# A change to a kernel

A Trainium2 kernel in raw Bass. Each change is traced through the code before it is run; then its result is given, and at the end why.

## The inputs

From the reference program:

~~~python
kernel_name = 'mk_seq_postln_d1_jaxref_r8_6c5482'
~~~

The reference program's inputs, by name, type and shape:

~~~text
L0_attn_x: float32 [32, 256, 128]
L0_attn_W_attn: float32 [384, 128]
L0_attn_W_proj: float32 [128, 128]
L0_attn_lora_attn_A: float32 [128, 64]
L0_attn_lora_attn_B: float32 [64, 384]
L0_attn_lora_proj_A: float32 [128, 64]
L0_attn_lora_proj_B: float32 [64, 128]
L0_attn_bn_gamma: float32 [384]
L0_attn_bn_beta: float32 [384]
L0_ffn_router_ln_scale: float32 [128]
L0_ffn_router_ln_bias: float32 [128]
L0_ffn_router_w: float32 [8, 128]
L0_ffn_router_b: float32 [8]
L0_ffn_expert_ln_scale: float32 [8, 128]
L0_ffn_expert_ln_bias: float32 [8, 128]
L0_ffn_w1: float32 [8, 512, 128]
L0_ffn_b1: float32 [8, 512]
L0_ffn_w2: float32 [8, 128, 512]
L0_ffn_b2: float32 [8, 128]
~~~

## The kernel

This version passes the check below. Parts that the changes do not touch are left out, as marked.

~~~python
from contextlib import ExitStack
import concourse.bass as bass
from concourse import mybir
F32 = mybir.dt.float32
BF16 = mybir.dt.bfloat16
F16 = mybir.dt.float16
I32 = mybir.dt.int32
U32 = mybir.dt.uint32
ALU = mybir.AluOpType
ACT = mybir.ActivationFunctionType
AXX = mybir.AxisListType.X
P = 128
MASKED = -1e30
EPS_BN = 1e-5
EPS_POST = 1e-5
EPS_FFN = 1e-6
RSQRT_GUESS = float(0x5F3759DF)
RSQRT_OPS = 14
class Progress:
    def __init__(self, eng, sem):
        self.eng, self.sem, self.base, self.n = eng, sem, 0, 0
    def did(self, ins):
        ins.then_inc(self.sem, 1)
        self.n += 1
    def settle(self):
        self.eng.wait_ge(self.sem, self.base + self.n)
def wait(eng, sem, value):
    if isinstance(value, int) and value <= 0:
        return
    eng.wait_ge(sem, value)
def run_steps(eng, step, total, unroll, front, back, progress=None, per_step=0):
    loops = (total - front - back) // unroll
    for k in range(front):
        step(k, k % unroll, k // unroll, k)
    if loops:
        start = progress.n if progress else 0
        with eng.Fori(0, loops) as i:
            if progress:
                progress.base = eng.snap(i * (unroll * per_step))
            for j in range(front, front + unroll):
                step(eng.snap(i * unroll + j), j % unroll, eng.snap(i + j // unroll), None)
            if progress:
                assert progress.n - start == unroll * per_step, (progress.n - start, unroll * per_step)
        if progress:
            progress.base, progress.n = 0, start + loops * unroll * per_step
    for k in range(front + loops * unroll, total):
        step(k, k % unroll, k // unroll, k)
def build(nc, x, w_attn, w_proj, la_a, la_b, lp_a, lp_b, gamma, beta, r_ls, r_lb, r_w, r_b,
          e_ls, e_lb, w1, b1, w2, b2, out):
    NB, T, C = x.shape
    E, H, _ = w1.shape
    R = la_a.shape[1]
    HC = H // P
    NTOK = NB * T
    NT = NTOK // P
# ... lines 56 to 65 stand in the diff
            return ctx.enter_context(nc.sbuf_tensor(name, shape, dt))
        def sem(name):
            return ctx.enter_context(nc.semaphore(name))
        bank = [ctx.enter_context(nc.psum_tensor(f"bank{i}", [P, 512], F32)) for i in range(8)]
        xT = sb("xT", [P, NTOK])
        x_all = sb("x_all", [P, NT, P])
# ... lines 72 to 74 left out
        oh_all = sb("oh_all", [P, NT, 2, E])
        pos_all = sb("pos_all", [P, NT, 2], I32)
        gates = sb("gates", [P, NT, 2])
        ypos = sb("ypos", [P, NT, 2], I32)
        late_used = [0]
        def late(shape):
            n, at = 1, late_used[0]
            for d in shape[1:]:
                n *= d
            late_used[0] += n
            assert late_used[0] <= NTOK
            names = "abcd"[:len(shape) - 1]
            return xT[:, at:at + n].rearrange(f"p ({' '.join(names)}) -> p {' '.join(names)}",
                                              **dict(zip(names, shape[1:])))
        ident = sb("ident", [P, P])
        ident_b = sb("ident_b", [P, P], BF16)
        mask_b = sb("mask_b", [P, P], BF16)
        before = sb("before", [P, P], F16)
        not_before = sb("not_before", [P, P], F16)
        ones_h = sb("ones_h", [P, P], F16)
        ones = sb("ones", [P, P])
        ones_b = sb("ones_b", [P, P], BF16)
# ... lines 97 to 103 stand in the diff
        CH, RING = 4, 4
        NCH = NT // CH
        xin = sb("xin", [P, RING, CH, 132])
        s_xin = [sem(f"s_xin{i}") for i in range(RING)]
        s_t1, s_cp1 = sem("s_t1"), sem("s_cp1")
        s_ev = [sem("s_ev_act"), sem("s_ev_dve")]
# ... lines 110 to 139 left out
        RW = sb("RW", [P, E])
# ... lines 141 to 146 left out
        s_w = [sem("s_w0"), sem("s_w1")]
        s_w1t, s_w2t, s_w1c, s_w2c, s_lbc, s_w1f, s_w1o = [sem(n) for n in (
            "s_w1t", "s_w2t", "s_w1c", "s_w2c", "s_lbc", "s_w1f", "s_w1o")]
        U = 4
# ... lines 151 to 160 left out
        rr_all = sb("rr_all", [P, NB, 2, TPB])
# ... lines 162 to 165 left out
        m_sum = sb("m_sum", [P, 2, TPB, E], F16)
        base_h = sb("base_h", [P, TPB, E], F16)
        ohr = sb("ohr", [P, TPB, 2, E])
        pos_i = sb("pos_i", [P, U, TPB, 2], I32)
        (s_xts, s_z, s_v, s_zs, s_vs, s_sc, s_mx, s_p, s_pt, s_pts, s_y, s_xh, s_xht, s_xhts,
         s_lg, s_oh, s_rk, s_pos, s_vv, s_ln, s_rr, s_yr, s_lr) = [sem(n) for n in (
# ... lines 172 to 197 stand in the diff
        w1c = late([P, 2, H])
        hs = late([P, 2, HC, P])
        ysb = late([P, XR, P])
        s_xg = [sem(f"s_xg{i}") for i in range(XR)]
# ... lines 202 to 221 stand in the diff
            def load_chunk(c, slot):
                sp.dma_start(xin[:, slot, :, 0:P], x_chunks[c]).then_inc(s_xin[slot], 16)
            for c in range(RING):
                load_chunk(c, c)
            with nc.allow_non_contiguous_dma(reason="small parameters, transposed"):
                for dst, src in ((wa[:], w_attn.rearrange("(i a) c -> i a c", a=3)), (wp[:], w_proj),
# ... lines 228 to 230 left out
                                 (rls[:], r_ls.unsqueeze(1)), (rlb[:], r_lb.unsqueeze(1)),
                                 (rb[:], r_b.unsqueeze(0)), (rwT[:], r_w.rearrange("e d -> d e")),
                                 (els[:], e_ls.rearrange("e d -> d e")), (elb[:], e_lb.rearrange("e d -> d e"))):
                    sp.dma_start(dst, src).then_inc(s_par, 16)
            sp.dma_start(b2_bc[:], b2.partition_broadcast(P)).then_inc(s_go, 16)
            with sp.Fori(1, NCH // RING) as i:
                for j in range(RING):
                    sp.wait_ge(s_t1, i * RING + (j - RING + 1))
# ... lines 239 to 246 stand in the diff
                sp.dma_start(w1n[:, slot], w1[e].rearrange("(k p) d -> p k d", p=P)).then_inc(s_w[slot], 16)
                sp.dma_start(w2n[:, slot], w2[e]).then_inc(s_w[slot], 16)
                sp.dma_start(b1r[:, slot], b1[e].unsqueeze(0)).then_inc(s_w[slot], 16)
            for e in range(2):
                load_expert(e, e)
# ... lines 252 to 257 stand in the diff
            sp.wait_ge(s_zero, 16)
# ... lines 259 to 265 stand in the diff
                    load_rows(k, slot)
                if known is None or known >= 4:
                    j = k - 4
# ... lines 269 to 280 stand in the diff
            pg.did(pool.memset(ones[:], 1.0))
            pg.did(pool.memset(ones_b[:], 1.0))
            pg.did(pool.memset(ones_h[:], 1.0))
            pg.did(pool.memset(cv3[:], 0.0))
            pg.did(pool.iota(base_h[:], [[0, TPB], [CAP // P, E]], base=0, channel_multiplier=0,
                             allow_small_or_imprecise_dtypes=True))
# ... lines 287 to 300 stand in the diff
                                      fill=0.0, base=0, channel_multiplier=1))
            pg.did(pool.affine_select(out=ident_b[:], in_=ones_b[:], pattern=[[-1, P]], compare_op=ALU.is_equal,
                                      fill=0.0, base=0, channel_multiplier=1))
            pg.did(pool.affine_select(out=mask_b[:], in_=mask_b[:], pattern=[[-1, P]], compare_op=ALU.is_ge,
                                      fill=MASKED, base=0, channel_multiplier=1))
            pg.did(pool.affine_select(out=before[:], in_=ones_h[:], pattern=[[1, P]], compare_op=ALU.is_gt,
                                      fill=0.0, base=0, channel_multiplier=-1))
# ... lines 308 to 310 left out
            pool.sem_inc(s_const, 1)
# ... lines 312 to 316 left out
            def scatter_step(b, q, use, known):
                wait(pool, s_pos, b + 1)
                own_wait(pool, s_own_pool)
                for t in range(TPB):
                    for c in range(2):
                        pool.indirect_dma_start(
# ... lines 323 to 347 stand in the diff
            mm, tr = pe.matmul, pe.transpose
            pe.wait_ge(s_const, 1)
            gram = bank[7][:, 0:P + 1]
            def gram_zero(start):
                return mm(gram, zeros[:], xin[:, 0, 0, 0:P + 1], start=start, stop=not start)
            pe.wait_ge(s_xin[0], 16)
            gram_zero(True)
            def chunk_step(k, q, use, known):
                pe.wait_ge(s_xin[q], use * 16 + 16)
                wait(pe, s_ev[q % 2], use * 2 + q // 2)
                for t in range(CH):
                    tr(bank[q % 2][:, t * P:(t + 1) * P], xin[:, q, t, 0:P], ident[:])
                for t in range(CH):
                    last = mm(gram, xin[:, q, t, 0:P], xin[:, q, t, 0:P + 1], start=False, stop=False)
                last.then_inc(s_t1, 1)
# ... lines 363 to 370 left out
            tr(bank[0][0:R, P:2 * P], pA[:], ident[:]).then_inc(s_fold_pe, 1)
# ... lines 372 to 375 left out
            mm(bank[3][0:1, 0:P], cov[:, P:P + 1], ident[:], start=True, stop=True).then_inc(s_fold_pe, 1)
# ... lines 377 to 380 left out
            mm(bank[2][:, P:2 * P], wp[:], wpmT[:], start=True, stop=True).then_inc(s_fold_pe, 1)
# ... lines 382 to 384 left out
            for g in range(3):
                last = mm(bank[1][:, g * (P + 1):(g + 1) * (P + 1)], wmT[:, g * P:(g + 1) * P], cov[:],
                          start=True, stop=True)
            last.then_inc(s_fold_pe, 1)
# ... lines 389 to 396 left out
            def expert_step(e, q, use, known):
# ... lines 398 to 400 left out
                for h in range(HC):
                    last = tr(bank[q][:, h * P:(h + 1) * P], w1n[:, q, h, :], ident[:])
                last.then_inc(s_w1t, 1)
                for h in range(HC):
                    last = tr(bank[2 + q][:, h * P:(h + 1) * P], w2n[:, q, h * P:(h + 1) * P], ident[:])
# ... lines 406 to 417 left out
            def add(t, weights, m, **kw):
# ... lines 419 to 425 left out
            def z_and_v(b, s, q):
# ... lines 427 to 430 left out
                for t in range(TPB):
                    o = bank[1][:, t * P:(t + 1) * P]
                    mm(o, ones_b[:], cv3[:], start=True, stop=False)
                    last = mm(o, xTs[:, s, t * P:(t + 1) * P], wvvT[:], start=False, stop=True)
# ... lines 435 to 444 left out
            def attend_step(k, q, use, known):
                has = {d: known is None or 0 <= known - d < NB for d in (-1, 1, 3, 4)}
# ... lines 447 to 449 left out
                if has[1]:
# ... lines 451 to 453 left out
                    for n in range(3):
                        last = tr(bank[4][:, n * P:(n + 1) * P], pr[:, s, n, :], ident[:])
                    last.then_inc(s_pt, 1)
                if has[-1]:
                    z_and_v(k + 1, (q + 1) % 2, q + 1)
                if has[3]:
# ... lines 460 to 462 left out
                    for t in range(TPB):
                        last = tr(bank[6][:, t * P:(t + 1) * P], xh[:, (q - 3) % U, t, :], ident[:])
                    last.then_inc(s_xht, 1)
                if has[-1]:
                    scores(k + 1, (q + 1) % 2)
                if has[1]:
# ... lines 469 to 476 left out
                    mm(bank[5][:, P:T], prT[:, s, 2, :], v1, start=False, stop=True).then_inc(s_y, 1)
                if has[3]:
# ... lines 479 to 481 left out
                    for t in range(TPB):
                        last = mm(logits[:, t * E:(t + 1) * E], xhT[:, s, t, :], RW[:],
                                  start=True, stop=True)
                    last.then_inc(s_lg, 1)
                if has[4]:
                    b, s = k - 4, q % 2
                    pe.wait_ge(s_oh, b + 1)
                    wait(pe, s_pos, b)
                    if known is None or known > 4:
                        rank_rest(1 - s)
                    add(0, before, m_sum[:, s, 0, :], start=False, stop=False)
# ... lines 493 to 500 stand in the diff
                    pe.wait_ge(s_xg[q], use * 16 + 16)
                    wait(pe, s_gts, k - 1)
                    tr(bank[q % 2][:, 0:P], xg[:, q, :], ident[:]).then_inc(s_gt, 1)
                if known is None or 0 <= known - 1 < NTILE:
                    j, s = k - 1, (q - 1) % 2
                    pe.wait_ge(s_gts, j + 1)
                    pe.wait_ge(s_w1s, j + 1)
                    wait(pe, s_hs, j - 1)
                    for h in range(HC):
                        last = mm(bank[2 + s][:, h * P:(h + 1) * P], w1c[:, s, h * P:(h + 1) * P], xgT[:, s, :],
                                  start=True, stop=True)
                    last.then_inc(s_h, 1)
                if known is None or 0 <= known - 2 < NTILE:
                    j, s = k - 2, q % 2
                    e = pe.value_load(tab_e[0:1, bass.ds(j, 1)], min_val=0, max_val=E - 1)
                    pe.wait_ge(s_hs, j + 1)
                    wait(pe, s_ys, j - 1)
                    for h in range(HC):
                        last = mm(bank[4 + s][:, 0:P], hs[:, s, h, :],
                                  w2T[:, bass.ds(e, 1), h, :].rearrange("p a d -> p (a d)"),
                                  start=(h == 0), stop=(h == HC - 1))
                    last.then_inc(s_yy, 1)
            run_steps(pe, ffn_step, NTILE + 2, XR, 4, 2)
        @block.scalar
        def _(act):
# ... lines 526 to 528 left out
            with act.Fori(0, NCH // 2) as i:
                act.wait_ge(s_t1, i * 2 + 1)
                cp(xT[:, bass.ds(i * (2 * CH * P), CH * P)], bank[0][:]).then_inc(s_ev[0], 1)
            def expert_step(e, q, use, known):
# ... lines 533 to 536 left out
                cp(w2T[:, bass.ds(e, 1), :, :].rearrange("p a h d -> p (a h d)"), bank[2 + q][:]).then_inc(s_w2c, 1)
# ... lines 538 to 542 left out
            def copy_xT(b, s):
                wait(act, s_sc, b - 1)
                cp(xTs[:, s, :], xT[:, bass.ds(b * T, T)]).then_inc(s_xts, 1)
            def copy_z_v(b, q):
                act.wait_ge(s_z, b + 1)
                wait(act, s_sc, b - 1)
                cp(zT[:, q % 2, :], bank[0][:, 0:T], bias=u_z[:]).then_inc(s_zs, 1)
                act.wait_ge(s_v, b + 1)
                wait(act, s_y, b - U + 1)
                cp(vs[:, q % U].rearrange("p t c -> p (t c)"), bank[1][:, 0:T]).then_inc(s_vs, 1)
            def attend_step(k, q, use, known):
                has = {d: known is None or 0 <= known - d < NB for d in (-2, -1, 0, 1, 2, 3)}
# ... lines 555 to 558 left out
                if has[0]:
# ... lines 560 to 562 left out
                    wait(act, s_yr, b - U + 1)
                    act.activation(pr[:, s, 0, :], bank[2 + s][:, 0:P], ACT.Exp, bias=nmax[:, s, 0:1],
                                   accum_out=rsum[:, q % U, 0:1])
                    act.activation(pr[:, s, 1:3, :].rearrange("p t c -> p (t c)"), bank[2 + s][:, P:3 * P], ACT.Exp,
                                   bias=nmax[:, s, 1:2], accum_out=rsum[:, q % U, 1:2]).then_inc(s_p, 1)
# ... lines 568 to 572 left out
                if has[-1]:
                    copy_z_v(k + 1, q + 1)
                if has[3]:
                    b, s = k - 3, (q - 3) % 2
                    act.wait_ge(s_xht, b + 1)
                    wait(act, s_lg, b - 1)
# ... lines 579 to 584 stand in the diff
                    act.activation(lnv[:, s], vv[:, s], ACT.Ln).then_inc(s_ln, 1)
                    act.wait_ge(s_ln, b + 1)
                    act.activation(rr_all[:, bass.ds(b, 1), :, :].rearrange("p a n t -> p (a n) t"), lnv[:, s], ACT.Exp,
                                   scale=-0.5).then_inc(s_rr, 1)
            run_steps(act, attend_step, NB + 3, U, 5, 3)
            act.wait_ge(s_gd, 1)
            act.activation(gates[:, :, 1], gd[:], ACT.Exp).then_inc(s_ge, 1)
            def ffn_step(k, q, use, known):
                if known is None or known < NTILE:
                    act.wait_ge(s_gt, k + 1)
                    wait(act, s_h, k - 1)
                    cp(xgT[:, q % 2, :], bank[q % 2][:, 0:P], bias=one_col[:]).then_inc(s_gts, 1)
                if known is None or 0 <= known - 1 < NTILE:
                    j, s = k - 1, (q - 1) % 2
                    act.wait_ge(s_h, j + 1)
# ... lines 600 to 605 stand in the diff
            def op(ins):
                pg.did(ins)
            def rsqrt(out_, in_, t_i, t_f):
                op(v.tensor_scalar(t_i, in_.bitcast(I32), 1, None, ALU.logical_shift_right))
                pg.settle()
                op(v.tensor_scalar(out_.bitcast(I32), t_i, -1.0, RSQRT_GUESS, ALU.mult, ALU.add))
                pg.settle()
                for _ in range(3):
                    op(v.tensor_tensor(t_f, out_, out_, ALU.mult))
                    pg.settle()
                    op(v.tensor_tensor(t_f, t_f, in_, ALU.mult))
                    pg.settle()
                    op(v.tensor_scalar(t_f, t_f, -0.5, 1.5, ALU.mult, ALU.add))
                    pg.settle()
                    op(v.tensor_tensor(out_, out_, t_f, ALU.mult))
                    pg.settle()
            v.wait_ge(s_const, 1)
            with v.Fori(0, NCH // 2) as i:
                v.wait_ge(s_t1, i * 2 + 2)
                v.tensor_copy(xT[:, bass.ds(i * (2 * CH * P) + CH * P, CH * P)], bank[1][:]).then_inc(s_ev[1], 1)
# ... lines 626 to 631 left out
            v.sem_inc(s_fold_dve, 1)
# ... lines 633 to 639 left out
            v.sem_inc(s_fold_dve, 1)
# ... lines 641 to 676 left out
            v.sem_inc(s_fold_dve, 1)
# ... lines 678 to 692 left out
            v.sem_inc(s_fold_dve, 1)
            def expert_step(e, q, use, known):
                wait(v, s_w1f, e - 1)
                v.tensor_scalar(l_bc[:, q, :], ones[:], el_d[:, bass.ds(e, 1)], None, ALU.mult).then_inc(s_lbc, 1)
                v.wait_ge(s_w1f, e + 1)
                v.scalar_tensor_tensor(out=w1T[:, bass.ds(e, 1), :].rearrange("p a h -> p (a h)"),
                                       in0=w1raw[:, q, :], scalar=els[:, bass.ds(e, 1)], in1=bank[4 + q][:],
                                       op0=ALU.mult, op1=ALU.add).then_inc(s_w1o, 1)
            run_steps(v, expert_step, E, 2, 2, 0)
# ... lines 702 to 711 stand in the diff
                def one_hots(b):
                    return oh_all[:, bass.ds(b * TPB, TPB), :, :]
                if has[0]:
                    b, s = k, q % 2
                    v.wait_ge(s_sc, b + 1)
                    wait(v, s_p, b - 1)
                    v.tensor_reduce(nmax[:, s, 0:1], bank[2 + s][:, 0:P], AXX, ALU.max, negate=True)
                    v.tensor_reduce(nmax[:, s, 1:2], bank[2 + s][:, P:3 * P], AXX, ALU.max,
                                    negate=True).then_inc(s_mx, 1)
                if has[3]:
                    b, slot = k - 3, (q - 3) % U
                    v.wait_ge(s_rr, b + 1)
                    wait(v, s_scat[slot], (use if q == 3 else use - 1) * (16 * 2 * TPB))
                    for t in range(TPB):
                        last = v.tensor_scalar(xh[:, slot, t, :], x_row(b, t), mv[:, (q - 3) % 2, t, 0:1],
                                               rr_all[:, bass.ds(b, 1), 1, t], ALU.subtract, ALU.mult)
                    last.then_inc(s_xh, 1)
                if has[4]:
                    v.wait_ge(s_lg, b4 + 1)
                if has[2]:
                    v.wait_ge(s_y, b2 + 1)
                    for t in range(TPB):
                        last = v.scalar_tensor_tensor(
                            out=x_row(b2, t), in0=bank[5][:, t * P:(t + 1) * P], scalar=rinv[:, s2, t:t + 1],
                            in1=x_row(b2, t), op0=ALU.mult, op1=ALU.add)
                    last.then_inc(s_yr, 1)
# ... lines 738 to 744 left out
                if has[5]:
                    with nc.allow_low_precision(reason="whole numbers below 2**24"):
                        op(v.tensor_reduce(pos_all[:, bass.ds(b5 * TPB, TPB), :], ohr[:], AXX, ALU.add))
                        v.tensor_reduce(pos_i[:, q5], ohr[:], AXX, ALU.add).then_inc(s_pos, 1)
                if has[4]:
                    for t in range(TPB):
                        op(v.max_index(ix8[:, t, :], mx8[:, t, :], lgb[:, t, :]))
                    v.tensor_tensor(gd[:, bass.ds(b4 * TPB, TPB)], mx8[:, :, 1], mx8[:, :, 0],
                                    ALU.subtract).then_inc(s_lr, 1)
# ... lines 754 to 769 left out
                if has[4]:
                    v.tensor_tensor(m_sum[:, s4], oh_all[:, bass.ds(b4 * TPB, TPB), 0, :],
                                    oh_all[:, bass.ds(b4 * TPB, TPB), 1, :], ALU.add).then_inc(s_oh, 1)
                if has[2]:
                    op(v.tensor_scalar(vv[:, s2, 0, :], mv[:, s2, :, 1], EPS_POST, None, ALU.add))
                    v.tensor_scalar(vv[:, s2, 1, :], mv[:, s2, :, 1], 1.0 + EPS_FFN, EPS_POST * EPS_FFN, ALU.mult,
                                    ALU.add).then_inc(s_vv, 1)
            PER_STEP = 1 + 2 + 1 + 2 + 2 + 1 + 1 + 2 + 1
# ... lines 778 to 880 stand in the diff
def kernel(**inputs):
    import numpy as np
    import concourse.bacc as bacc
    from concourse.bass_utils import run_bass_kernel_spmd
# ... lines 885 to 889 left out
        args.append(nc.dram_tensor(name, a.shape, mybir.dt.from_np(a.dtype), kind="ExternalInput").ap())
# ... lines 891 to 895 left out
~~~

## The check

Each version is built for the chip and then run in the instruction-level simulator with its race detector on. The run must end, and the outputs must be finite and agree with the reference within bounds. A version can fail by a data race, a semaphore race, a deadlock, NaN or inf, wrong values, a read of memory that it has not written, or a refusal by the build. The simulator fills memory that was never written with NaN and refuses most reads of bytes that still belong to an earlier tile. The race detector takes semaphore waits and drains, with what follows from them, as order. Queue order serves between TensorE's matmuls and transposes, except in the row-tile case below; on another engine it does not order a compute instruction's write after an earlier compute instruction's read, whatever the distance. It also counts as data races, when nothing orders them, two engines on one PSUM bank and 32-partition quadrant, reads included; two matmuls from different row tiles of one tiling mode into one bank and quadrant; and two Pool instructions in which different Q7 cores both read or both write the same 16 partitions, the cores being counted from each operand's start partition. A wait on an engine's compute instruction covers its earlier compute instructions. Most reads of SBUF or PSUM bytes last written under another tensor's name are refused, padding included.

## Change 1, to the kernel above

~~~diff
--- before.py
+++ after.py
@@ -56,10 +56,13 @@
     TPB = T // P
     CAP = NTOK + P
     DUMMY = E * CAP
-    NTILE = 2 * NT + E - 1 + 1
-    NTILE += NTILE % 2
+    NB0 = 22
+    NG = 2 * E
+    NTILE = 2 * NT + NG
+    NTILE0 = 2 * NB0 * TPB + E
+    assert NTILE % 4 == 0 and NTILE <= 2 * P and NTILE - NTILE0 >= 2 * NB0
     assert C == P and TPB == 2
-    queue = nc.dram_tensor("queue", [DUMMY + E * P, P], F32, kind="Internal").ap()
+    queue = nc.dram_tensor("queue", [DUMMY + NG * P, P], F32, kind="Internal").ap()
     yrows = nc.dram_tensor("yrows", [NTILE * P, P], F32, kind="Internal").ap()
     with ExitStack() as ctx:
         def sb(name, shape, dt=F32):
@@ -97,7 +100,7 @@
         zeros = sb("zeros", [P, P])
         inv_c = sb("inv_c", [1, P])
         iota_e = sb("iota_e", [P, E])
-        part = sb("part", [P, 1])
+        ebase = sb("ebase", [P, E])
         one_col = sb("one_col", [P, 1])
         s_const, s_par, s_go = sem("s_const"), sem("s_par"), sem("s_go")
         s_pe, s_dve, s_act, s_pool = sem("s_pe"), sem("s_dve"), sem("s_act"), sem("s_pool")
@@ -172,26 +175,30 @@
             "s_xts", "s_z", "s_v", "s_zs", "s_vs", "s_sc", "s_mx", "s_p", "s_pt", "s_pts", "s_y", "s_xh",
             "s_xht", "s_xhts", "s_lg", "s_oh", "s_rk", "s_pos", "s_vv", "s_ln", "s_rr", "s_yr", "s_lr")]
         s_scat = [sem(f"s_scat{i}") for i in range(U)]
-        cnt = sb("cnt", [P, E])
-        tiles, incl, tb0 = sb("tiles", [P, E]), sb("incl", [P, E]), sb("tb0", [P, E])
-        ebase = sb("ebase", [P, E])
-        shift = sb("shift", [P, E + 1])
-        e_iota = sb("e_iota", [1, E + 1])
-        j_iota = sb("j_iota", [1, NTILE])
-        cmp = sb("cmp", [1, NTILE, E])
-        kP_iota = sb("kP_iota", [P, NT])
-        full = sb("full", [P, E, NT])
-        ej = sb("ej", [1, NTILE])
-        cmp9 = sb("cmp9", [1, NTILE, E + 1])
-        rowf = sb("rowf", [1, NTILE])
-        tab_row, tab_e = sb("tab_row", [1, NTILE], I32), sb("tab_e", [1, NTILE], I32)
-        padp = sb("padp", [P, E], I32)
-        padf = sb("padf", [P, E])
+        n0_h = sb("n0_h", [P, E], F16)
+        n_all = sb("n_all", [P, E])
+        n_g = sb("n_g", [P, 2, E])
+        base_g = sb("base_g", [P, 2, E])
+        tiles_i, tiles_s = sb("tiles_i", [P, NG], I32), sb("tiles_s", [P, NG], I32)
+        tiles, incl, tb0 = sb("tiles", [P, NG]), sb("incl", [P, NG]), sb("tb0", [P, NG])
+        look = sb("look", [P, 2, NG + 1])
+        g_iota = sb("g_iota", [P, NG + 1])
+        j_iota = sb("j_iota", [P, 2])
+        cmp = sb("cmp", [P, 2, NG])
+        part_j = sb("part_j", [P, 2])
+        pick = sb("pick", [P, 2, NG + 1])
+        picked = sb("picked", [P, 2, 2, NG + 1])
+        tab_p = sb("tab_p", [P, 2, 2])
+        tab = sb("tab", [1, 2, NTILE], I32)
+        tab_row, tab_e = tab[:, 0, :], tab[:, 1, :]
+        ends_i = sb("ends_i", [1, E], I32)
         ohs = late([P, NT * 2, E])
         yf = sb("yf", [P, NT * 2])
         gd = sb("gd", [P, NT])
-        s_tot, s_tab, s_pad, s_padd, s_zero, s_gd, s_ge, s_gates = [sem(n) for n in (
-            "s_tot", "s_tab", "s_pad", "s_padd", "s_zero", "s_gd", "s_ge", "s_gates")]
+        gsum = sb("gsum", [P, NT])
+        s_n0, s_tot, s_tabp, s_tabt, s_tab, s_pad, s_padd, s_zero, s_gd, s_ge = [sem(n) for n in (
+            "s_n0", "s_tot", "s_tabp", "s_tabt", "s_tab", "s_pad", "s_padd", "s_zero", "s_gd", "s_ge")]
+        s_ypos = sem("s_ypos")
         XR = 4
         xg = late([P, XR, P])
         xgT = late([P, 2, P])
@@ -202,20 +209,25 @@
         s_yo = [sem(f"s_yo{i}") for i in range(XR)]
         s_gt, s_gts, s_w1s, s_h, s_hs, s_yy, s_ys = [sem(n) for n in (
             "s_gt", "s_gts", "s_w1s", "s_h", "s_hs", "s_yy", "s_ys")]
-        gy = late([P, 2, TPB, 2, P])
-        yidx = sb("yidx", [P, 2, TPB, 2], I32)
-        acc = late([P, 2, TPB, P])
-        osb = late([P, 4, TPB, P])
-        st7, mv7, r7 = sb("st7", [P, TPB, 6]), sb("mv7", [P, TPB, 2]), sb("r7", [P, TPB])
-        v7, t7, t7i = sb("v7", [P, TPB]), sb("t7", [P, TPB]), sb("t7i", [P, TPB], I32)
-        s_yi, s_comb, s_os = sem("s_yi"), sem("s_comb"), sem("s_os")
-        s_gy = [sem("s_gy0"), sem("s_gy1")]
-        s_out = [sem(f"s_out{i}") for i in range(4)]
+        gy = late([P, U, TPB, 2, P])
+        yidx = sb("yidx", [P, U, TPB, 2], I32)
+        st7, mv7 = sb("st7", [P, TPB, 6]), sb("mv7", [P, TPB, 2])
+        neg_mv = sb("neg_mv", [P, NT, 2])
+        eps_col = sb("eps_col", [P, 1])
+        ln7, r7 = sb("ln7", [P, 2, TPB]), sb("r7", [P, 2, TPB])
+        sh7 = sb("sh7", [P, 2, TPB])
+        s_yi, s_comb, s_mv, s_ln7, s_r7, s_sh7, s_os, s_out = [sem(n) for n in (
+            "s_yi", "s_comb", "s_mv", "s_ln7", "s_r7", "s_sh7", "s_os", "s_out")]
+        s_gy = [sem(f"s_gy{i}") for i in range(U)]
         N_PARAM = 14
         s_own_dve, s_own_pool = sem("s_own_dve"), sem("s_own_pool")
         def own_wait(eng, s_own):
             eng.sem_inc(s_own, 1)
         out_v = out.rearrange("b (j p) c -> b p j c", p=P)
+        s_x1 = sem("s_x1")
+        zero_col = sb("zero_col", [P, 1])
+        def x_row(b, t):
+            return x_all[:, bass.ds(b * TPB + t, 1), :].rearrange("p a c -> p (a c)")
         block = ctx.enter_context(nc.Block())
         @block.sync
         def _(sp):
@@ -239,8 +251,8 @@
                     sp.wait_ge(s_cp1, i * RING + (j - RING + 1))
                     load_chunk(i * RING + j, j)
             wait(sp, s_const, 1)
-            sp.dma_start(queue[DUMMY:DUMMY + E * P, :].rearrange("(a p) c -> p a c", p=P),
-                         zeros[:, :].unsqueeze(1).to_broadcast([P, E, P])).then_inc(s_zero, 16)
+            sp.dma_start(queue[DUMMY:DUMMY + NG * P, :].rearrange("(a p) c -> p a c", p=P),
+                         zeros[:, :].unsqueeze(1).to_broadcast([P, NG, P])).then_inc(s_zero, 16)
             def load_expert(e, slot):
                 wait(sp, s_w2t, e - 1)
                 wait(sp, s_w1f, e - 1)
@@ -252,6 +264,10 @@
             with sp.Fori(1, E // 2) as i:
                 for j in range(2):
                     load_expert(sp.snap(i * 2 + j), j)
+            sp.wait_ge(s_pad, 1)
+            for e in range(E):
+                end = sp.value_load(ends_i[0:1, e:e + 1], min_val=e * CAP, max_val=e * CAP + NTOK)
+                sp.dma_start(queue[bass.ds(end, P), :], zeros[:]).then_inc(s_padd, 16)
             for q in range(U):
                 sp.wait_ge(s_scat[q], 16 * 2 * TPB * (NB // U))
             sp.wait_ge(s_padd, 16 * E)
@@ -259,7 +275,7 @@
             sp.wait_ge(s_tab, 1)
             def load_rows(j, slot):
                 wait(sp, s_gt, j - XR + 1)
-                row = sp.value_load(tab_row[0:1, bass.ds(j, 1)], min_val=0, max_val=DUMMY + (E - 1) * P)
+                row = sp.value_load(tab_row[0:1, bass.ds(j, 1)], min_val=0, max_val=DUMMY + (NG - 1) * P)
                 sp.dma_start(xg[:, slot], queue[bass.ds(row, P), :]).then_inc(s_xg[slot], 16)
             def ffn_step(k, slot, use, known):
                 if known is None or known < NTILE:
@@ -269,12 +285,10 @@
                     wait(sp, s_ys, j + 1)
                     sp.dma_start(yrows[bass.ds(j * P, P), :], ysb[:, slot]).then_inc(s_yo[slot], 16)
             run_steps(sp, ffn_step, NTILE + 4, XR, 4, 4)
-            def store_step(b, slot, use, known):
-                wait(sp, s_os, b + 1)
-                sp.dma_start(out_v[b], osb[:, slot]).then_inc(s_out[slot], 16)
-            run_steps(sp, store_step, NB, 4, 0, 0)
-            for q in range(4):
-                sp.wait_ge(s_out[q], 16 * (NB // 4))
+            with sp.Fori(0, NB) as b:
+                sp.wait_ge(s_os, b + 1)
+                sp.dma_start(out_v[b], x_all[:, bass.ds(b * TPB, TPB), :]).then_inc(s_out, 16)
+            sp.wait_ge(s_out, 16 * NB)
         @block.gpsimd
         def _(pool):
             pg = Progress(pool, s_pool)
@@ -287,14 +301,18 @@
             pg.did(pool.memset(zeros[:], 0.0))
             pg.did(pool.memset(inv_c[:], 1.0 / C))
             pg.did(pool.memset(one_col[:], 1.0))
+            pg.did(pool.memset(zero_col[:], 0.0))
             for s in range(RING):
                 pg.did(pool.memset(xin[:, s, :, P:P + 1], 1.0))
             pg.did(pool.memset(mask_b[:], 0.0))
             pg.did(pool.iota(iota_e[:], [[1, E]], base=0, channel_multiplier=0, allow_small_or_imprecise_dtypes=True))
-            pg.did(pool.iota(e_iota[:], [[1, E + 1]], base=0, channel_multiplier=0, allow_small_or_imprecise_dtypes=True))
-            pg.did(pool.iota(j_iota[:], [[1, NTILE]], base=0, channel_multiplier=0, allow_small_or_imprecise_dtypes=True))
-            pg.did(pool.iota(kP_iota[:], [[P, NT]], base=0, channel_multiplier=0, allow_small_or_imprecise_dtypes=True))
-            pg.did(pool.iota(part[:], [[0, 1]], base=0, channel_multiplier=1, allow_small_or_imprecise_dtypes=True))
+            pg.did(pool.iota(g_iota[:], [[1, NG + 1]], base=0, channel_multiplier=0, allow_small_or_imprecise_dtypes=True))
+            pg.did(pool.iota(look[:, 1, 0:NG], [[0, 2], [1, E]], base=0, channel_multiplier=0,
+                             allow_small_or_imprecise_dtypes=True))
+            pg.did(pool.memset(look[:, 1, NG:NG + 1], E - 1.0))
+            pg.did(pool.memset(eps_col[:], EPS_POST))
+            pg.did(pool.iota(j_iota[:], [[P, 2]], base=0, channel_multiplier=1, allow_small_or_imprecise_dtypes=True))
+            pg.did(pool.iota(base_g[:, 0, :], [[CAP, E]], base=0, channel_multiplier=0, allow_small_or_imprecise_dtypes=True))
             pg.did(pool.iota(ebase[:], [[CAP, E]], base=0, channel_multiplier=0, allow_small_or_imprecise_dtypes=True))
             pg.settle()
             pg.did(pool.affine_select(out=ident[:], in_=ones[:], pattern=[[-1, P]], compare_op=ALU.is_equal,
@@ -323,25 +341,23 @@
                             out=queue, out_offset=bass.IndirectOffsetOnAxis(pos_i[:, q, t, c:c + 1], 0),
                             in_=xh[:, q, t, :], in_offset=None).then_inc(s_scat[q], 16)
             run_steps(pool, scatter_step, NB, U, 0, 0)
-            pool.wait_ge(s_pad, 1)
-            for e in range(E):
-                pool.indirect_dma_start(out=queue, out_offset=bass.IndirectOffsetOnAxis(padp[:, e:e + 1], 0),
-                                        in_=zeros[:], in_offset=None).then_inc(s_padd, 16)
-            for q in range(XR):
-                n = len(range(q, NTILE, XR))
-                pool.wait_ge(s_yo[q], 16 * n)
-            def gather_step(b, q, use, known):
-                s = q % 2
-                wait(pool, s_comb, b - 1)
-                pool.tensor_copy(yidx[:, s], ypos[:, bass.ds(b * TPB, TPB), :]).then_inc(s_yi, 1)
+            def gather_step(b, r, use, first):
+                wait(pool, s_comb, b - U + 1)
+                pool.tensor_copy(yidx[:, r], ypos[:, bass.ds(b * TPB, TPB), :]).then_inc(s_yi, 1)
                 wait(pool, s_yi, b + 1)
                 own_wait(pool, s_own_pool)
                 for t in range(TPB):
                     for c in range(2):
                         pool.indirect_dma_start(
-                            out=gy[:, s, t, c, :], out_offset=None, in_=yrows,
-                            in_offset=bass.IndirectOffsetOnAxis(yidx[:, s, t, c:c + 1], 0)).then_inc(s_gy[s], 16)
-            run_steps(pool, gather_step, NB, 2, 2, 0)
+                            out=gy[:, r, t, c, :], out_offset=None, in_=yrows,
+                            in_offset=bass.IndirectOffsetOnAxis(yidx[:, r, t, c:c + 1], 0)).then_inc(s_gy[r], 16)
+            for first, last, n_tiles in ((0, NB0, NTILE0), (NB0, NB, NTILE)):
+                for q in range(XR):
+                    pool.wait_ge(s_yo[q], 16 * len(range(q, n_tiles, XR)))
+                if first == 0:
+                    pool.wait_ge(s_ypos, 1)
+                run_steps(pool, lambda n, q, use, known: gather_step(n + first, (q + first) % U, use, known),
+                          last - first, U, U if first == 0 else 0, 0)
         s_fold_pe, s_fold_dve = sem("s_fold_pe"), sem("s_fold_dve")
         @block.tensor
         def _(pe):
@@ -493,8 +509,16 @@
                     add(1, ones_h, m_sum[:, s, 0, :], start=False, stop=False)
                     add(1, before, m_sum[:, s, 1, :], start=False, stop=False).then_inc(s_rk, 1)
             run_steps(pe, attend_step, NB + 4, U, 5, 4)
+            pe.wait_ge(s_n0, 1)
+            mm(bank[4][:, 0:E], ones_h[:], n0_h[:], start=True, stop=True)
             pe.wait_ge(s_pos, NB)
             rank_rest((NB - 1) % 2).then_inc(s_tot, 1)
+            pe.wait_ge(s_tabp, 1)
+            for kind in range(2):
+                for h in range(2):
+                    last = mm(bank[4][0:1, (kind * 2 + h) * P:(kind * 2 + h + 1) * P], tab_p[:, h, kind:kind + 1],
+                              ident[:], start=True, stop=True)
+            last.then_inc(s_tabt, 1)
             pe.wait_ge(s_tab, 1)
             def ffn_step(k, q, use, known):
                 if known is None or known < NTILE:
@@ -579,6 +603,11 @@
                     cp(xhT[:, s].rearrange("p t c -> p (t c)"), bank[6][:, 0:T], bias=one_col[:]).then_inc(s_xhts, 1)
                 if has[-2]:
                     copy_xT(k + 2, q % 2)
+                if has[3]:
+                    for t in range(TPB):
+                        last = act.activation(x_row(k - 3, t), x_row(k - 3, t), ACT.Identity, bias=zero_col[:],
+                                              scale=rr_all[:, bass.ds(k - 3, 1), 0, t])
+                    last.then_inc(s_x1, 1)
                 if has[2]:
                     b, s = k - 2, q % 2
                     act.wait_ge(s_vv, b + 1)
@@ -600,6 +629,24 @@
                     wait(act, s_yy, j - 1)
                     act.activation(hs[:, s].rearrange("p h t -> p (h t)"), bank[2 + s][:], ACT.Gelu).then_inc(s_hs, 1)
             run_steps(act, ffn_step, NTILE + 1, 2, 4, 1)
+            act.preload_act_table_set("natural_log_exp_and_others")
+            def norm_step(b, s, use, known):
+                mine = neg_mv[:, bass.ds(b * TPB, TPB), :]
+                act.wait_ge(s_mv, b + 1)
+                act.activation(ln7[:, s], mine[:, :, 1], ACT.Ln, bias=eps_col[:], scale=-1.0).then_inc(s_ln7, 1)
+                act.wait_ge(s_ln7, b + 1)
+                act.activation(r7[:, s], ln7[:, s], ACT.Exp, scale=-0.5).then_inc(s_r7, 1)
+                act.wait_ge(s_r7, b + 1)
+                for t in range(TPB):
+                    last = act.activation(sh7[:, s, t:t + 1], mine[:, t, 0:1], ACT.Identity, bias=zero_col[:],
+                                          scale=r7[:, s, t:t + 1])
+                last.then_inc(s_sh7, 1)
+                act.wait_ge(s_sh7, b + 1)
+                for t in range(TPB):
+                    last = act.activation(x_row(b, t), x_row(b, t), ACT.Identity, bias=sh7[:, s, t:t + 1],
+                                          scale=r7[:, s, t:t + 1])
+                last.then_inc(s_os, 1)
+            run_steps(act, norm_step, NB, 2, 0, 0)
         @block.vector
         def _(v):
             pg = Progress(v, s_dve)
@@ -702,10 +749,12 @@
             v.wait_ge(s_cp1, NCH)
             lgb = bank[5][:, T:T + TPB * E].rearrange("p (t e) -> p t e", e=E)
             rkb = bank[7][:, 0:TPB * E].rearrange("p (t e) -> p t e", e=E)
-            def x_row(b, t):
-                return x_all[:, bass.ds(b * TPB + t, 1), :].rearrange("p a c -> p (a c)")
             def attend_step(k, q, use, known):
                 has = {d: known is None or 0 <= known - d < NB for d in (0, 1, 2, 3, 4, 5)}
+                if known == NB + 1:
+                    with nc.allow_low_precision(reason="whole numbers up to 2 * NT"):
+                        v.tensor_reduce(n0_h[:], oh_all[:, 0:NB0 * TPB].rearrange("p t k e -> p e (t k)"),
+                                        AXX, ALU.add).then_inc(s_n0, 1)
                 b2, q2, s2 = k - 2, (q - 2) % U, q % 2
                 b4, s4 = k - 4, q % 2
                 b5, q5 = k - 5, (q - 5) % U
@@ -778,103 +827,139 @@
             run_steps(v, attend_step, NB + 5, U, 8, 5, progress=pg, per_step=PER_STEP)
             v.sem_inc(s_gd, 1)
             v.wait_ge(s_tot, 1)
-            ends = bank[7][:, 0:E]
-            op(v.tensor_scalar(padf[:], ends, part[:], None, ALU.add))
-            op(v.tensor_tensor(cnt[:], ends, ebase[:], ALU.subtract))
-            pg.settle()
-            op(v.tensor_copy(padp[:], padf[:]))
-            op(v.tensor_tensor(full[:], cnt[:].unsqueeze(2).to_broadcast([P, E, NT]),
-                               kP_iota[:].unsqueeze(1).to_broadcast([P, E, NT]), ALU.is_gt))
+            ends, n0 = bank[7][:, 0:E], bank[4][:, 0:E]
+            op(v.tensor_copy(ends_i[:], ends[0:1, :]))
+            op(v.tensor_tensor(n_all[:], ends, base_g[:, 0, :], ALU.subtract))
+            op(v.tensor_copy(n_g[:, 0, :], n0))
             pg.settle()
             v.sem_inc(s_pad, 1)
-            op(v.tensor_reduce(tiles[:], full[:], AXX, ALU.add))
-            pg.settle()
-            op(v.tensor_tensor_scan(out=incl[:], data0=ones[:, 0:E], data1=tiles[:], initial=0.0,
+            op(v.tensor_tensor(n_g[:, 1, :], n_all[:], n_g[:, 0, :], ALU.subtract))
+            op(v.tensor_tensor(base_g[:, 1, :], base_g[:, 0, :], n_g[:, 0, :], ALU.add))
+            pg.settle()
+            op(v.tensor_scalar(tiles_i[:], n_g[:].rearrange("p g e -> p (g e)"), P - 1.0, None, ALU.add))
+            pg.settle()
+            op(v.tensor_scalar(tiles_s[:], tiles_i[:], P.bit_length() - 1, None, ALU.logical_shift_right))
+            pg.settle()
+            op(v.tensor_copy(tiles[:], tiles_s[:]))
+            pg.settle()
+            op(v.tensor_tensor_scan(out=incl[:], data0=ones[:, 0:NG], data1=tiles[:], initial=0.0,
                                     op0=ALU.mult, op1=ALU.add))
             pg.settle()
             op(v.tensor_tensor(tb0[:], incl[:], tiles[:], ALU.subtract))
-            op(v.tensor_scalar(shift[:, E:E + 1], incl[:, E - 1:E], -float(P), float(DUMMY), ALU.mult, ALU.add))
-            pg.settle()
-            op(v.scalar_tensor_tensor(out=shift[:, 0:E], in0=tb0[:], scalar=-float(P), in1=ebase[:],
+            op(v.tensor_scalar(look[:, 0, NG:NG + 1], incl[:, NG - 1:NG], -float(P), float(DUMMY), ALU.mult, ALU.add))
+            op(v.tensor_tensor(cmp[:], j_iota[:].unsqueeze(2).to_broadcast([P, 2, NG]),
+                               incl[:].unsqueeze(1).to_broadcast([P, 2, NG]), ALU.is_ge))
+            pg.settle()
+            op(v.scalar_tensor_tensor(out=look[:, 0, 0:NG], in0=tb0[:], scalar=-float(P),
+                                      in1=base_g[:].rearrange("p g e -> p (g e)"), op0=ALU.mult, op1=ALU.add))
+            op(v.tensor_reduce(part_j[:], cmp[:], AXX, ALU.add))
+            pg.settle()
+            op(v.tensor_tensor(pick[:], part_j[:].unsqueeze(2).to_broadcast([P, 2, NG + 1]),
+                               g_iota[:].unsqueeze(1).to_broadcast([P, 2, NG + 1]), ALU.is_equal))
+            pg.settle()
+            op(v.tensor_tensor(picked[:], pick[:].unsqueeze(2).to_broadcast([P, 2, 2, NG + 1]),
+                               look[:].unsqueeze(1).to_broadcast([P, 2, 2, NG + 1]), ALU.mult))
+            pg.settle()
+            op(v.tensor_reduce(tab_p[:], picked[:], AXX, ALU.add))
+            pg.settle()
+            op(v.scalar_tensor_tensor(out=tab_p[:, :, 0], in0=j_iota[:], scalar=float(P), in1=tab_p[:, :, 0],
                                       op0=ALU.mult, op1=ALU.add))
-            op(v.tensor_tensor(cmp[:], j_iota[:].unsqueeze(2).to_broadcast([1, NTILE, E]),
-                               incl[0:1, :].unsqueeze(1).to_broadcast([1, NTILE, E]), ALU.is_ge))
-            pg.settle()
-            op(v.tensor_reduce(ej[:], cmp[:], AXX, ALU.add))
-            pg.settle()
-            op(v.tensor_tensor(cmp9[:], ej[:].unsqueeze(2).to_broadcast([1, NTILE, E + 1]),
-                               e_iota[:].unsqueeze(1).to_broadcast([1, NTILE, E + 1]), ALU.is_equal))
-            op(v.tensor_scalar(tab_e[:], ej[:], float(E - 1), None, ALU.min))
-            pg.settle()
-            op(v.tensor_tensor(cmp9[:], cmp9[:], shift[0:1, :].unsqueeze(1).to_broadcast([1, NTILE, E + 1]), ALU.mult))
-            pg.settle()
-            op(v.tensor_reduce(rowf[:], cmp9[:], AXX, ALU.add))
-            pg.settle()
-            op(v.scalar_tensor_tensor(out=tab_row[:], in0=j_iota[:], scalar=float(P), in1=rowf[:],
-                                      op0=ALU.mult, op1=ALU.add))
+            pg.settle()
+            v.sem_inc(s_tabp, 1)
+            v.wait_ge(s_tabt, 1)
+            op(v.tensor_copy(tab[:], bank[4][0:1, :].rearrange("p (n j) -> p n j", n=2)[:, :, 0:NTILE]))
             pg.settle()
             v.sem_inc(s_tab, 1)
-            def late_routing():
-                op(v.tensor_tensor(ohs[:], oh_all[:].rearrange("p t k e -> p (t k) e"),
-                                   shift[:, 0:E].unsqueeze(1).to_broadcast([P, NT * 2, E]), ALU.mult))
-                v.wait_ge(s_ge, 1)
-                op(v.tensor_scalar(gd[:], gates[:, :, 1], 1.0, None, ALU.add))
+            def late_routing(part):
+                if part == 0:
+                    n0_rows = NB0 * TPB * 2
+                    for g, rows in enumerate((slice(0, n0_rows), slice(n0_rows, NT * 2))):
+                        n = rows.stop - rows.start
+                        op(v.tensor_tensor(ohs[:, rows, :], oh_all[:].rearrange("p t k e -> p (t k) e")[:, rows, :],
+                                           look[:, 0, g * E:(g + 1) * E].unsqueeze(1).to_broadcast([P, n, E]),
+                                           ALU.mult))
+                    v.wait_ge(s_ge, 1)
+                    op(v.tensor_scalar(gsum[:], gates[:, :, 1], 1.0, None, ALU.add))
+                elif part == 1:
+                    op(v.tensor_reduce(yf[:], ohs[:], AXX, ALU.add))
+                    op(v.reciprocal(gates[:, :, 0], gsum[:]))
+                else:
+                    op(v.tensor_tensor(ypos[:].rearrange("p t k -> p (t k)"),
+                                       pos_all[:].rearrange("p t k -> p (t k)"), yf[:], ALU.subtract))
+                    op(v.tensor_tensor(gates[:, :, 1], gates[:, :, 1], gates[:, :, 0], ALU.mult))
                 pg.settle()
-                op(v.tensor_reduce(yf[:], ohs[:], AXX, ALU.add))
-                op(v.reciprocal(gates[:, :, 0], gd[:]))
-                pg.settle()
-                op(v.tensor_tensor(ypos[:].rearrange("p t k -> p (t k)"), pos_all[:].rearrange("p t k -> p (t k)"),
-                                   yf[:], ALU.subtract))
-                op(v.tensor_tensor(gates[:, :, 1], gates[:, :, 1], gates[:, :, 0], ALU.mult))
-                pg.settle()
-                v.sem_inc(s_gates, 1)
-            late_routing()
             v.wait_ge(s_go, 16)
-            def ffn_step(k, q, use, known):
-                if known is None or known < NTILE:
+            def ffn_part(k, q, used, fetch, finish):
+                if fetch:
                     e = v.value_load(tab_e[0:1, bass.ds(k, 1)], min_val=0, max_val=E - 1)
                     wait(v, s_h, k - 1)
                     v.tensor_copy(w1c[:, q % 2, :], w1T[:, bass.ds(e, 1), :].rearrange("p a h -> p (a h)")
                                   ).then_inc(s_w1s, 1)
-                if known is None or 0 <= known - 2 < NTILE:
+                if finish:
                     j, s, slot = k - 2, q % 2, (q - 2) % XR
                     e = v.value_load(tab_e[0:1, bass.ds(j, 1)], min_val=0, max_val=E - 1)
                     v.wait_ge(s_yy, j + 1)
-                    wait(v, s_yo[slot], (use if q >= 2 else use - 1) * 16)
+                    wait(v, s_yo[slot], used * 16)
                     v.tensor_tensor(ysb[:, slot, :], bank[4 + s][:, 0:P],
                                     b2_bc[:, bass.ds(e, 1), :].rearrange("p a c -> p (a c)"), ALU.add
                                     ).then_inc(s_ys, 1)
-            run_steps(v, ffn_step, NTILE + 2, XR, 6, 2)
-            def comb_step(b, q, use, known):
-                s = q % 2
+            def ffn_step(k, q, use, known):
+                ffn_part(k, q, use if q >= 2 else use - 1, True, known is None or known >= 2)
+                if known in (1, 2, 3):
+                    late_routing(known - 1)
+                if known == 3:
+                    v.sem_inc(s_ypos, 1)
+            K0 = NTILE + 2 - 2 * NB0
+            run_steps(v, ffn_step, K0, XR, 4 + K0 % XR, 0)
+            def combine_half(b, r, use, half, stats=True, moments=True):
+                pg.settle()
+                if half == 0:
+                    wait(v, s_gy[r], use * 64 + 64)
                 for t in range(TPB):
-                    op(v.tensor_scalar(acc[:, s, t, :], x_all[:, bass.ds(b * TPB + t, 1), :].rearrange("p a c -> p (a c)"),
-                                       rr_all[:, bass.ds(b, 1), 0, t], None, ALU.mult))
-                pg.settle()
-                v.wait_ge(s_gy[s], (use * 2 + q // 2) * 64 + 64)
-                for c in range(2):
-                    for t in range(TPB):
-                        base = acc[:, s, t, :]
-                        op(v.scalar_tensor_tensor(
-                            out=acc[:, s, t, :], in0=gy[:, s, t, c, :],
-                            scalar=gates[:, bass.ds(b * TPB + t, 1), c], in1=base, op0=ALU.mult, op1=ALU.add))
-                    pg.settle()
-                v.sem_inc(s_comb, 1)
+                    last = v.scalar_tensor_tensor(
+                        out=x_row(b, t), in0=gy[:, r, t, half, :], scalar=gates[:, bass.ds(b * TPB + t, 1), half],
+                        in1=x_row(b, t), op0=ALU.mult, op1=ALU.add)
+                    if half == 0:
+                        op(last)
+                if half == 1:
+                    last.then_inc(s_comb, 1)
+                if half == 0 and moments:
+                    store_moments(b - 2)
+                if stats:
+                    moments_half(b - 1, half)
+                else:
+                    op(v.tensor_copy(mv7[:], mv7[:]))
+            def moments_half(b, half):
                 for t in range(TPB):
-                    op(v.bn_stats(st7[:, t, :], acc[:, s, t, :]))
-                pg.settle()
-                own_wait(v, s_own_dve)
-                for t in range(TPB):
-                    op(v.bn_aggr(mv7[:, t, :], st7[:, t, :]))
-                pg.settle()
-                op(v.tensor_scalar(v7[:], mv7[:, :, 1], EPS_POST, None, ALU.add))
-                pg.settle()
-                rsqrt(r7[:], v7[:], t7i[:], t7[:])
-                wait(v, s_out[q], use * 16)
-                v.tensor_scalar(osb[:, q, 0, :], acc[:, s, 0, :], mv7[:, 0, 0:1], r7[:, 0:1], ALU.subtract, ALU.mult)
-                v.tensor_scalar(osb[:, q, 1, :], acc[:, s, 1, :], mv7[:, 1, 0:1], r7[:, 1:2], ALU.subtract,
-                                ALU.mult).then_inc(s_os, 1)
-            run_steps(v, comb_step, NB, 4, 4, 0, progress=pg, per_step=11 + RSQRT_OPS)
+                    if half == 0:
+                        op(v.bn_stats(st7[:, t, :], x_row(b, t)))
+                    else:
+                        op(v.bn_aggr(mv7[:, t, :], st7[:, t, :]))
+            def store_moments(b):
+                v.tensor_scalar(neg_mv[:, bass.ds(b * TPB, TPB), :], mv7[:], -1.0, None, ALU.mult).then_inc(s_mv, 1)
+            v.wait_ge(s_x1, NB)
+            def both_step(m, q, use, known):
+                k, kq = m + K0, (q + K0) % XR
+                ffn_part(k, kq, (K0 - 2) // XR + use * (2 * U // XR) + (q + (K0 - 2) % XR) // XR,
+                         known is None or known + K0 < NTILE, True)
+                combine_half(use * U + q // 2, q // 2, use, q % 2, known is None or known >= 2,
+                             known is None or known >= 4)
+            BOTH = 2 * NB0
+            run_steps(v, both_step, BOTH, 2 * U, 4 + (BOTH - 4 - 2) % (2 * U), 2, progress=pg, per_step=3)
+            def tail_step(n, q, use, known):
+                b, r = n + NB0, (q + NB0) % U
+                b_use = use + NB0 // U + (q + NB0 % U) // U
+                for half in range(2):
+                    combine_half(b, r, b_use, half)
+            NB1 = NB - NB0
+            run_steps(v, tail_step, NB1, U, NB1 % U, 0, progress=pg, per_step=6)
+            pg.settle()
+            store_moments(NB - 2)
+            moments_half(NB - 1, 0)
+            pg.settle()
+            moments_half(NB - 1, 1)
+            pg.settle()
+            store_moments(NB - 1)
 NAMES = ("x", "W_attn", "W_proj", "lora_attn_A", "lora_attn_B", "lora_proj_A", "lora_proj_B", "bn_gamma", "bn_beta")
 FFN_NAMES = ("router_ln_scale", "router_ln_bias", "router_w", "router_b", "expert_ln_scale", "expert_ln_bias",
              "w1", "b1", "w2", "b2")
~~~

### Trace

1. Hunks in order.
- Constants: `NB0 = 22`, `NG = 2*E`, new `NTILE`, `NTILE0`; `queue` pad grows to `NG*P` rows.
- `part` is dropped and `ebase` moves up.
- Routing tables are replaced by `n0_h`, `n_g`, `base_g`, `look`, `tab_p`, `tab`, `ends_i`, `gsum`; new semaphores `s_n0`, `s_tabp`, `s_tabt`, `s_ypos`.
- `gy`, `yidx` get `U` slots; `acc`, `osb` go; `neg_mv`, `ln7`, `r7`, `sh7`, one `s_out`, `s_x1`.
- SP: larger zero fill, pad DMAs at `value_load(ends_i)`, stores from `x_all`.
- Pool: new iotas, pad scatter removed, gathers in two phases.
- PE: matmuls into `bank[4]` for `n0` and the table.
- ACT: in-place scaling of `x_row(k - 3, t)`, and `norm_step`.
- DVE: `n0_h` reduce, new tables, split `late_routing`, `both_step`, `tail_step`.

2. Shapes. The inputs print the sizes: `L0_attn_x` is [32, 256, 128] and `L0_ffn_w1` is [8, 512, 128]. `C == P` and `TPB == 2` give T = 256. `bank[q][:, h*P:(h+1)*P]` with a whole-bank copy points to HC = 4. The new assert needs `2*NT + E - 88 >= 44` and `2*NT + NG <= 256`. With E = 8, NT = 64 (NB = 32) gives NTILE = 144, NTILE0 = 96, a difference of 48 ≥ 44, and 144 % 4 = 0. These values meet the assert and serve as working numbers below.

3. The new ACT write of `x_row(k - 3, t)`. Does it follow every DVE access of that row? With b = k − 3, ACT first passes `act.wait_ge(s_xht, b + 1)` in the earlier `has[3]` block of the same step. PE raises `s_xht` after transposing `xh[:, (q-3)%U]`; its wait on `s_xh` lies in lines 460 to 462, left out. DVE raises `s_xh` on the `tensor_scalar(xh, x_row(b, t), ...)` that reads the row, and this covers the earlier residual add and statistics. The scale `rr_all[b, 0]` was written by ACT in the previous step; DVE waits `s_rr >= b + 1` before `xh`, so the same chain orders it. The later DVE use stands behind `v.wait_ge(s_x1, NB)`.

4. `n0` in `bank[4]`. DVE reduces at `known == NB + 1`: with total NB + 5 = 37, front 8, back 5, the loop runs 6 trips and steps 32 to 36 are static, so step 33 is known. `oh_all` for batches 0 to 21 was written by step 25. PE passes `s_n0 >= 1` and writes `bank[4][:, 0:E]`. The last earlier user is ACT copying the `pr` transposes of batch 31 out of `bank[4]`; PE's `s_y` matmul for that batch reads `prT`, whose wait is in lines 469 to 476, not printed. DVE reads `n0` after `s_tot`, raised by a later PE matmul. The table matmuls wait `s_tabp`, which follows the settles that cover that read. `tab` is copied after `s_tabt`; FFN matmuls into `bank[4]` follow `pe.wait_ge(s_tab, 1)`. The bank passes from hand to hand.

5. Pad DMAs. `sp.wait_ge(s_pad, 1)` follows the settled copy of `ends_i`. The zero rows `queue[end:end+128]` are written while the last scatters may still be in flight; scatters of expert e land below `end`, and `end + 128 <= e*CAP + NTOK + P`. The byte ranges are disjoint. How the detector bounds an indirect destination, the Trainium skill does not say. A part-full group-0 tile reads on into group-1 rows or the zero pad, all written before `load_rows` by the waits on `s_scat`, `s_padd`, `s_zero`.

6. Tables. Tiles per group are `(n + 127) >> 7`. Group 0 has at most 88 + 8 = 96 = NTILE0 tiles; the total stays at or below 128 + 16. `tab_p[p, h]` holds tile j = p + 128h; the matmuls place kind k, half h at column (2k + h)·128, and `"p (n j)"` with n = 2 reads 256 per kind, cut to 144. `ypos = pos − look` gives `tb0*P` plus the rank inside the group. The index arithmetic agrees.

7. Deadlock question between gathers and FFN. K0 = 146 − 44 = 102. At m = 0, DVE finishes tile 100 and waits `s_gy[0] >= 64`. Pool needs `s_yo[q] >= 16*24`, tiles 0 to 95. SP at step k loads k, then stores k − 4; storing 95 is step 99, and load 99 needs `s_gt >= 96`. PE passes that earlier. `s_ypos` comes at step 3. No cycle. The `used` count at m = 0 is 25 + 0 + 0 = 25 for tile 100, slot 0; at m = 8 it is 27 for tile 108. Both are right.

8. `s_yo` waits by Pool. Store j in a slot follows `s_ys`, which follows DVE's wait for store j − 4, so one DMA per slot is in flight and 384 has one meaning. For `s_gy[r]`, gather b follows `s_comb >= b − 3`, after DVE's wait on the previous use. In phase 2, b = 22 has r = 2; DVE computes `b_use = 0 + 5 + (0+2)//4 = 5`, waiting 384, the sixth use of slot 2. Correct. `s_out` is waited only at its total.

9. Progress counts. With stats, half 0 has 2 + 2 ops and half 1 has 2: six per batch, so `per_step=3` and `6` hold. Front is 4 + 38 % 8 = 10, with 4 loop trips and 2 back.

10. Ordering of `x_row` inside `combine_half`. Half 1 opens with `pg.settle()`, covering half 0's counted adds. The half-1 adds carry only `s_comb`, but `moments_half` follows with counted ops, and the next settle covers earlier instructions. So `bn_stats(x_row(b − 1))` reads finished rows. `bn_aggr` reads `st7` after the settle. `store_moments(b − 2)` reads `mv7` after the settle, and the next `bn_aggr` write follows a settle over the later `bn_stats`. In the tail each step has a settle between. ACT overwrites `x_row(b)` after `s_mv >= b + 1`, which covers `bn_stats(b)`.

11. The first trip of `both_step`. At m = 0, `known = 0`, so `stats` is False and the branch runs `op(v.tensor_copy(mv7[:], mv7[:]))`. Who writes `mv7` before this read? It is its own tensor, `sb("mv7", [P, TPB, 2])`, a name introduced at that line, so the earlier Pool memsets printed do not touch it. Its only real writer is `bn_aggr(mv7[:, t, :], ...)` in `moments_half` half 1, first run at m = 3. The attention statistics use `mv`. At m = 0, DVE reads 16 bytes per partition that nothing has written. The NaN fill is copied onto itself and is overwritten at m = 3, before `store_moments(0)` at m = 4, so no output sees it. The read itself is still of unwritten memory, and happens on every schedule.

12. ACT `norm_step`. Each hop has its own wait (`s_ln7`, `s_r7`, `s_sh7`). Slot s is rewritten two batches later; the waits of batch b − 1 cover batch b − 2's reads. `Ln(−1·(−var) + eps)` and `x·r − mean·r` give the norm. `preload_act_table_set` is a builder call not printed elsewhere.

13. Weighing. No printed race, semaphore fault or cycle was found. The self-copy of `mv7` at m = 0 reads unwritten bytes with certainty, and the check lists such a read as a failure. It would pass only if that copy of NaN fill goes unflagged. Possible earlier faults, less certain: the pad DMAs beside in-flight scatters, or a builder refusal. The forecast is a read of unwritten memory.

Verdict before the run: it reads memory that it has not written, or goes out of bounds (chance of passing: 30 in 100).

### Result

The version read memory that it had not written, or went out of bounds.

~~~text
RuntimeError: Attempt to read data for sbuf tensor mv7 (id: 117) accessed memory that's uninitialized
~~~

## Trying a fix

Step 11 found this fault: the message's `mv7` is the operand of `v.tensor_copy(mv7[:], mv7[:])` at m = 0. The bytes need a writer ordered before DVE. A Pool memset ahead of `s_const` supplies it and keeps the copy's counted increment.

~~~diff
--- before.py
+++ after.py
@@ -312,4 +312,5 @@
             pg.did(pool.memset(look[:, 1, NG:NG + 1], E - 1.0))
             pg.did(pool.memset(eps_col[:], EPS_POST))
+            pg.did(pool.memset(mv7[:], 0.0))
             pg.did(pool.iota(j_iota[:], [[P, 2]], base=0, channel_multiplier=1, allow_small_or_imprecise_dtypes=True))
             pg.did(pool.iota(base_g[:, 0, :], [[CAP, E]], base=0, channel_multiplier=0, allow_small_or_imprecise_dtypes=True))
~~~

The memset stands before Pool's printed `pg.settle()`, and DVE passes `v.wait_ge(s_const, 1)` before any use of `mv7`, so the copy reads zeros and no write races. It adds no tensor, and `pg.did` keeps Pool's count consistent. DVE's counts stay three per step. `bn_aggr` replaces the zeros before `store_moments(0)`. What remains is a second fault in the later combine or norm steps; the printed waits there appear complete. Chance of passing: 83 in 100.

The patched version passed the check.

The run confirms that initialised `mv7` satisfies the check and that the later combine and norm steps pass in the simulator; the patched version was not run on a chip. The memset gives the copy written bytes to read and adds no wait. Only the discarded value differs, so the patch quiets the check and leaves the results as they were. It gives up no part of the change, and the filler copies stay. "DVE's counts stay three per step" is false: in the loop half 0 counts four and half 1 two, averaging three.

## Why change 1 failed

The rule comes from the check and the message: a read of unwritten memory such as this `tensor_copy`'s fails the run even when the value is discarded. Before the change this combine loop had no self-copy, and it ran `bn_aggr` into `mv7` before its reads in every step.

The copy also has a use: as a counted op it lets the next `pg.settle()` cover the half-1 adds, which are not counted themselves. The memset leaves that cover in place.

By the code, a chip would not be harmed by the original read: the bytes are overwritten at m = 3 before use (not run).

The trace in hindsight. Step 11 decided it. The failing run settled step 13's doubts: the copy was flagged, the build was accepted, and the pad DMAs beside the scatters, all issued before that copy, gave no report. The patched version's pass also covers, through to the end, steps 10 and 12, which the failing run had not completed. Step 2's sizes (E = 8, NT = 64) follow from the printed inputs and meet the assert, and steps 4, 6, 7 and 8 use them. Steps 3 and 4 rested on left-out waits for `s_xh` and `prT`. The trace named no second certain fault, and the run showed none.

To carry over. When a change adds a read, be it only a filler such as a self-copy in the prologue trips of a pipelined loop, find a write of its source under that name that is ordered before it; the check refuses most reads without one, even though the value is thrown away.
